# A change to a kernel

A Trainium2 kernel in Tile. Each change is traced through the code before it is run; then its result is given, and at the end why.

## The inputs

From the reference program:

~~~python
kernel_name = 'mk_gnn_preln_d1_gnn_r32_7f1e64'
_drawn_inputs = setup_inputs
def setup_inputs(seed: int=0):
    np.random.seed(seed)
    _w = jnp.asarray
    def _rec_inputs():
        import jax
        import jax.numpy as jnp
        _gk = jax.random.key(seed)
        x = -0.0003929 + 0.9999 * jax.random.normal(jax.random.fold_in(_gk, 1), (512, 1024), jnp.float32)
        _s = jax.random.randint(jax.random.fold_in(_gk, 2), (4096,), 0, 512, jnp.int32)
        _d = jax.random.randint(jax.random.fold_in(_gk, 3), (4096,), 0, 512, jnp.int32)
        _loop = jnp.arange(512, dtype=jnp.int32)
        src = jnp.concatenate([_s, _d, _loop])
        dst = jnp.concatenate([_d, _s, _loop])
        _o = jnp.argsort(dst, stable=True)
        src = src[_o]
        dst = dst[_o]
        return (x, src, dst)
    x, src, dst = _rec_inputs()
    def _L0_gnn_setup():
        import jax, jax.numpy as jnp
        import numpy as np
        NH, NO = (128, 384)
        N = NH + NO
        E_HH, E_OO, E_HO = (256, 1280, 512)
        E = E_HH + E_OO + E_HO
        D = 1024
        key = jax.random.key(seed)
        ks = jax.random.split(key, 12)
        w = lambda k, s: jax.random.normal(k, s, jnp.float32) * 0.02
        return {'n_f': jax.random.normal(ks[0], (N, D), jnp.float32), 'W_hh': w(ks[1], (2 * D, D)), 'b_hh': jnp.zeros((D,), jnp.float32), 'W_oo': w(ks[2], (2 * D, D)), 'b_oo': jnp.zeros((D,), jnp.float32), 'W_ho': w(ks[3], (2 * D, D)), 'b_ho': jnp.zeros((D,), jnp.float32), 'W_a': w(ks[4], (D, 1)), 'b_a': jnp.zeros((1,), jnp.float32), 'W_hn': w(ks[5], (2 * D, D)), 'b_hn': jnp.zeros((D,), jnp.float32), 'W_on': w(ks[6], (2 * D, D)), 'b_on': jnp.zeros((D,), jnp.float32), 'edge_src': jax.random.randint(ks[7], (E,), 0, N, jnp.int32), 'edge_dst': jax.random.randint(ks[8], (E,), 0, N, jnp.int32)}
    _L0_gnn_all = _L0_gnn_setup()
    _L0_gnn_in = {k: v for k, v in _L0_gnn_all.items() if k in ('W_hh', 'b_hh', 'W_oo', 'b_oo', 'W_ho', 'b_ho', 'W_a', 'b_a', 'W_hn', 'b_hn', 'W_on', 'b_on')}
    del _L0_gnn_all
    return {'x': x, 'src': src, 'dst': dst, 'L0_gnn_W_hh': _L0_gnn_in['W_hh'], 'L0_gnn_b_hh': _L0_gnn_in['b_hh'], 'L0_gnn_W_oo': _L0_gnn_in['W_oo'], 'L0_gnn_b_oo': _L0_gnn_in['b_oo'], 'L0_gnn_W_ho': _L0_gnn_in['W_ho'], 'L0_gnn_b_ho': _L0_gnn_in['b_ho'], 'L0_gnn_W_a': _L0_gnn_in['W_a'], 'L0_gnn_b_a': _L0_gnn_in['b_a'], 'L0_gnn_W_hn': _L0_gnn_in['W_hn'], 'L0_gnn_b_hn': _L0_gnn_in['b_hn'], 'L0_gnn_W_on': _L0_gnn_in['W_on'], 'L0_gnn_b_on': _L0_gnn_in['b_on']}
def setup_inputs(seed=0):
    import zlib
    import numpy as np
    out = dict(_drawn_inputs(seed))
    spreads = {'L0_gnn_b_hh': (0.0, 2.0),
     'L0_gnn_b_oo': (0.0, 2.0),
     'L0_gnn_b_ho': (0.0, 0.8),
     'L0_gnn_b_hn': (0.0, 0.1),
     'L0_gnn_b_on': (0.0, 0.1)}
    factors = {'L0_gnn_W_hh': 8.0, 'L0_gnn_W_oo': 8.0, 'L0_gnn_W_ho': 6.667, 'L0_gnn_W_a': 6.285}
    for name, (base, spread) in spreads.items():
        noise = np.random.default_rng([zlib.crc32(name.encode()), seed]).standard_normal(out[name].shape)
        drawn = base * np.exp(spread * noise) if base else spread * noise
        out[name] = jnp.asarray(drawn.astype(out[name].dtype))
    for name, factor in factors.items():
        out[name] = (out[name] * factor).astype(out[name].dtype)
    return out
~~~

## The kernel

This version passes the check below.

~~~python
from collections import deque
from contextlib import ExitStack
import concourse.bass as bass
import concourse.tile as tile
from concourse import bass_isa, mybir
from concourse._compat import with_exitstack
from concourse.masks import make_identity
F32 = mybir.dt.float32
F32R = mybir.dt.float32r
BF16 = mybir.dt.bfloat16
F16 = mybir.dt.float16
I32 = mybir.dt.int32
AF = mybir.ActivationFunctionType
ALU = mybir.AluOpType
AX = mybir.AxisListType
PSUM = bass.MemoryType.PSUM
TCARGS = dict(schedule_with_timeline_sim=True)
LOW = -1.0e38
EPS = 1e-5
NPIECE = 16
LEAD = -1.0
GATHER = 3.0
BWAIT = 2.0
MAT_AFTER = 12.0
EDGE_COST = 2.8
STEP = 0.648
UP = 2.0 ** 15
FIRST_POOL = (2,)
ZONE_POOL = [(1, 2, 3)] * 17
def layernorm_relu(nc, pool, xt, out, tag):
    P, D = xt.shape
    st = pool.tile([P, 2, 6], F32, name=f"{tag}_st")
    for c in range(2):
        nc.vector.bn_stats(out=st[:, c], in_=xt[:, c * (D // 2):(c + 1) * (D // 2)])
    mv = pool.tile([P, 2], F32, name=f"{tag}_mv")
    nc.vector.bn_aggr(out=mv, in_=st)
    v = pool.tile([P, 4], F32, name=f"{tag}_rs")
    nc.vector.tensor_scalar(v[:, 0:1], mv[:, 1:2], EPS, None, op0=ALU.add)
    nc.scalar.activation(v[:, 3:4], v[:, 0:1], AF.Sqrt)
    nc.vector.reciprocal(v[:, 1:2], v[:, 3:4])
    nc.vector.tensor_tensor(v[:, 2:3], v[:, 1:2], v[:, 1:2], ALU.mult)
    nc.vector.tensor_scalar(v[:, 2:3], v[:, 2:3], v[:, 0:1], -0.5, op0=ALU.mult, op1=ALU.mult)
    nc.vector.tensor_scalar(v[:, 2:3], v[:, 2:3], 1.5, v[:, 1:2], op0=ALU.add, op1=ALU.mult)
    nc.vector.tensor_scalar(v[:, 3:4], mv[:, 0:1], v[:, 2:3], -1.0, op0=ALU.mult, op1=ALU.mult)
    nc.scalar.activation(out, xt, AF.Relu, bias=v[:, 3:4], scale=v[:, 2:3])
def general_path(tc, x, src, dst, W, b, w_a, b_a, out):
    nc = tc.nc
    N, D = x.shape
    P = 128
    KD = D // P
    MT = N // P
    NT = src.shape[0] // P
    H = 512
    NH = D // H
    types = [("hh", 0, 2), ("oo", 2, 12), ("ho", 12, NT)]
    kinds = {}
    for t, lo, hi in types:
        for j in range(lo, hi):
            kinds[j] = t
    with ExitStack() as ctx:
        cp = ctx.enter_context(tc.tile_pool(name="ge_c", bufs=1))
        wp = ctx.enter_context(tc.tile_pool(name="ge_w", bufs=1))
        wk = ctx.enter_context(tc.tile_pool(name="ge_k", bufs=2))
        ps = ctx.enter_context(tc.tile_pool(name="ge_p", bufs=2, space=PSUM))
        pa = ctx.enter_context(tc.tile_pool(name="ge_a", bufs=1, space=PSUM))
        ident = cp.tile([P, P], F32, name="ge_ident")
        make_identity(nc, ident)
        ones = cp.tile([1, P], F32, name="ge_ones")
        nc.vector.memset(ones, 1.0)
        onec = cp.tile([P, 1], F32, name="ge_onec")
        nc.vector.memset(onec, 1.0)
        iota = cp.tile([P, N], F32, name="ge_iota")
        nc.gpsimd.iota(iota, pattern=[[1, N]], base=0, channel_multiplier=0,
                       allow_small_or_imprecise_dtypes=True)
        wab = cp.tile([P, D], F32, name="ge_wa")
        nc.sync.dma_start(out=wab, in_=w_a.rearrange("d o -> o d").to_broadcast([P, D]))
        bab = cp.tile([P, 1], F32, name="ge_ba")
        nc.sync.dma_start(out=bab, in_=b_a[None, :].to_broadcast([P, 1]))
        idx = {}
        for name, ap in (("s", src), ("d", dst)):
            row_i = wk.tile([NT, P], I32, name=f"ge_{name}ri")
            nc.sync.dma_start(out=row_i, in_=ap.rearrange("(j p) -> j p", p=P))
            row = wk.tile([NT, P], F32, name=f"ge_{name}r")
            nc.vector.tensor_copy(row, row_i)
            pt = ps.tile([P, H], F32, name="ge_mm")
            nc.tensor.transpose(pt[:, :NT], row, ident[:NT, :NT])
            f = cp.tile([P, NT], F32, name=f"ge_{name}f")
            nc.vector.tensor_copy(f, pt[:, :NT])
            i = cp.tile([P, NT], I32, name=f"ge_{name}i")
            nc.vector.tensor_copy(i, f)
            idx[name] = (f, i)
        src_f, src_i = idx["s"]
        dst_f, dst_i = idx["d"]
        h = cp.tile([P, MT, D], F32, name="ge_h")
        hT = cp.tile([P, KD, N], F32, name="ge_hT")
        for m in range(MT):
            xt = wk.tile([P, D], F32, name="ge_x")
            nc.sync.dma_start(out=xt, in_=x[m * P:(m + 1) * P])
            layernorm_relu(nc, wk, xt, h[:, m], "ge")
            for k in range(KD):
                pt = ps.tile([P, H], F32, name="ge_mm")
                nc.tensor.transpose(pt[:, :P], h[:, m, k * P:(k + 1) * P], ident)
                nc.scalar.copy(hT[:, k, m * P:(m + 1) * P], pt[:, :P])
        def half_product(lhsT, w_top, bias, put, ms):
            for n in range(NH):
                wt = wp.tile([P, KD, H], F32, name="ge_wt")
                nc.sync.dma_start(
                    out=wt, in_=w_top[:, n * H:(n + 1) * H].rearrange("(k p) n -> p k n", p=P))
                if bias is not None:
                    bt = wk.tile([1, H], F32, name="ge_bt")
                    nc.sync.dma_start(out=bt, in_=bias[None, n * H:(n + 1) * H])
                for m in ms:
                    pt = ps.tile([P, H], F32, name="ge_mm")
                    for k in range(KD):
                        nc.tensor.matmul(pt, lhsT[:, k, m * P:(m + 1) * P], wt[:, k], start=(k == 0),
                                         stop=(k == KD - 1 and bias is None))
                    if bias is not None:
                        nc.tensor.matmul(pt, ones, bt, start=False, stop=True)
                    put(m, n, pt)
        tabs = {}
        for t, _, _ in types:
            for part in range(2):
                tab = tc.dram_tile([N, D], F32, name=f"ge_t_{t}{part}")
                tabs[t, part] = tab
                def put(m, n, pt, tab=tab):
                    o = wk.tile([P, H], F32, name="ge_o")
                    nc.scalar.copy(o, pt)
                    nc.scalar.dma_start(out=tab[m * P:(m + 1) * P, n * H:(n + 1) * H], in_=o)
                half_product(hT, W[t][part * D:(part + 1) * D], b[t] if part else None, put, range(MT))
        L = cp.tile([P, NT], F32, name="ge_L")
        R = cp.tile([P, N], F32, name="ge_R")
        nc.vector.memset(R, LOW)
        for j in range(NT):
            a = wk.tile([P, D], F32, name="ge_ga")
            nc.gpsimd.indirect_dma_start(out=a, out_offset=None, in_=tabs[kinds[j], 0],
                                         in_offset=bass.IndirectOffsetOnAxis(ap=src_i[:, j:j + 1], axis=0))
            c = wk.tile([P, D], F32, name="ge_gb")
            nc.gpsimd.indirect_dma_start(out=c, out_offset=None, in_=tabs[kinds[j], 1],
                                         in_offset=bass.IndirectOffsetOnAxis(ap=dst_i[:, j:j + 1], axis=0))
            nc.vector.tensor_tensor(a, a, c, ALU.add)
            nc.vector.scalar_tensor_tensor(c, a, 0.0, wab, op0=ALU.max, op1=ALU.mult,
                                           accum_out=L[:, j:j + 1])
            nc.vector.tensor_tensor(L[:, j:j + 1], L[:, j:j + 1], bab, ALU.add)
            pen = wk.tile([P, N], F32, name="ge_pen")
            nc.vector.tensor_scalar(pen, iota, dst_f[:, j:j + 1], LOW, op0=ALU.not_equal, op1=ALU.mult)
            nc.vector.scalar_tensor_tensor(R, pen, L[:, j:j + 1], R, op0=ALU.add, op1=ALU.max)
        M = cp.tile([P, N], F32, name="ge_M")
        nc.gpsimd.partition_all_reduce(M, R, P, bass_isa.ReduceOp.max)
        nc.vector.tensor_scalar(M, M, LOW / 2, None, op0=ALU.max)
        mat_ps = pa.tile([P, MT, N], F32, name="ge_mat")
        for j in range(NT):
            pen = wk.tile([P, N], F32, name="ge_pen")
            nc.vector.tensor_scalar(pen, iota, dst_f[:, j:j + 1], LOW, op0=ALU.not_equal, op1=ALU.mult)
            nc.vector.scalar_tensor_tensor(pen, pen, L[:, j:j + 1], M, op0=ALU.add, op1=ALU.subtract)
            ex = wk.tile([P, N], F32, name="ge_ex")
            nc.scalar.activation(ex, pen, AF.Exp)
            oh = wk.tile([P, N], F32, name="ge_oh")
            nc.vector.tensor_scalar(oh, iota, src_f[:, j:j + 1], None, op0=ALU.is_equal)
            for s in range(MT):
                nc.tensor.matmul(mat_ps[:, s], oh[:, s * P:(s + 1) * P], ex, start=(j == 0), stop=(j == NT - 1))
        mat = cp.tile([P, MT, N], F32, name="ge_mats")
        for s in range(MT):
            nc.vector.tensor_copy(mat[:, s], mat_ps[:, s])
        rden = cp.tile([P, MT], F32, name="ge_rden")
        for m in range(MT):
            pt = ps.tile([P, H], F32, name="ge_mm")
            for s in range(MT):
                nc.tensor.matmul(pt[:, :1], mat[:, s, m * P:(m + 1) * P], onec, start=(s == 0), stop=(s == MT - 1))
            nc.vector.tensor_scalar(rden[:, m:m + 1], pt[:, :1], 0.5, None, op0=ALU.max)
        nc.vector.reciprocal(rden, rden)
        zT = cp.tile([P, KD, N], F32, name="ge_zT")
        for k in range(KD):
            pt = ps.tile([P, H], F32, name="ge_mm")
            for s in range(MT):
                nc.tensor.matmul(pt, h[:, s, k * P:(k + 1) * P], mat[:, s], start=(s == 0), stop=(s == MT - 1))
            nc.vector.tensor_copy(zT[:, k], pt)
        top = cp.tile([P, MT, D], F32, name="ge_top")
        for t, ms in (("hn", range(0, 1)), ("on", range(1, MT))):
            def put_top(m, n, pt):
                nc.scalar.copy(top[:, m, n * H:(n + 1) * H], pt)
            half_product(hT, W[t][:D], b[t], put_top, ms)
            def put_out(m, n, pt):
                cols = slice(n * H, (n + 1) * H)
                o = wk.tile([P, H], F32, name="ge_o")
                nc.vector.scalar_tensor_tensor(o, pt, rden[:, m:m + 1], top[:, m, cols],
                                               op0=ALU.mult, op1=ALU.add)
                xt = wk.tile([P, H], F32, name="ge_xo")
                nc.sync.dma_start(out=xt, in_=x[m * P:(m + 1) * P, cols])
                nc.vector.scalar_tensor_tensor(o, o, 0.0, xt, op0=ALU.max, op1=ALU.add)
                nc.scalar.dma_start(out=out[m * P:(m + 1) * P, cols], in_=o)
            half_product(zT, W[t][D:], None, put_out, ms)
def fast_path(tc, x, src, dst, W, b, w_a, b_a, out):
    nc = tc.nc
    N, D = x.shape
    P = 128
    KD = D // P
    MT = N // P
    NT = src.shape[0] // P
    H = 512
    NH = D // H
    WD = 64
    groups = [("hh", 0, 2)] + [("oo", 2 + 5 * i, 7 + 5 * i) for i in range(2)] + \
             [("ho", 12 + 7 * i, 19 + 7 * i) for i in range(8)]
    NG = len(groups)
    GM = 7
    first = {"hh": 0, "oo": 1, "ho": 3}
    BI = {t: i for i, t in enumerate(b)}
    ctx = ExitStack()
    with ctx:
        pool = lambda name, bufs, **k: ctx.enter_context(tc.tile_pool(name=name, bufs=bufs, **k))
        cp = pool("c", 1)
        wp = pool("w", NPIECE)
        rp = pool("raw", 3)
        big = pool("big", 1)
        pd = pool("pd", 2, space=PSUM)
        pe = pool("pe", 3, space=PSUM)
        h_tab = tc.dram_tile([N, D], F32, name="h_tab")
        top_tab = tc.dram_tile([N, D], F32, name="top_tab")
        g_tab = tc.dram_tile([N, D], F32, name="g_tab")
        dst_row = tc.dram_tile([NT, P], F16, name="dst_row")
        a_tab = {("ho", n): tc.dram_tile([N, H], F32, name=f"a_ho{n}") for n in range(NH)}
        a_oo = tc.dram_tile([N, D], F32, name="a_oo")
        for n in range(NH):
            a_tab["oo", n] = a_oo[:, n * H:(n + 1) * H]
        class Unit:
            def __init__(self, rows, on_pool, pool):
                self.rows, self.on_pool, self.pool = rows, on_pool, pool
                self.raw, self.halves = {}, ({}, {})
            def place(self, s, i):
                return self.pool[s](i) if isinstance(self.pool, list) else self.pool.tile([P, 2, H], F32R, name="piece")
            def load(self, i, spare=False):
                self.raw[i] = (wp if spare else rp).tile([P, 2, H], F32, name="piece" if spare else "raw")
                nc.sync.dma_start(out=self.raw[i], in_=self.rows(i))
            def hi(self, i):
                hi = self.place(0, i)
                nc.scalar.copy(hi, self.raw[i])
                self.halves[0][i] = hi
            def lo(self, i):
                lo = self.place(1, i)
                eng = nc.gpsimd if i in self.on_pool else nc.vector
                eng.tensor_tensor(lo, self.raw[i], self.halves[0][i].bitcast(F32), ALU.subtract)
                self.halves[1][i] = lo
        def load_unit(rows, on_pool, pool=None, defer=False, count=KD // 2):
            u = Unit(rows, on_pool, pool or wp)
            if defer:
                return u
            for i in range(count):
                u.load(i)
                u.hi(i)
                u.lo(i)
            return u.halves
        def load_w(t, part, n, on_pool, pool=None, defer=False):
            w = W[t][part * D:(part + 1) * D, n * H:(n + 1) * H].rearrange("(i k p) n -> i p k n", k=2, p=P)
            return load_unit(lambda i: w[i], on_pool, pool, defer)
        def product(pt, lh, ll, unit, start=True, stop=True):
            his, los = unit
            for k in range(KD):
                s = start and k == 0
                nc.tensor.matmul(pt, lh(k), his[k // 2][:, k % 2], start=s, stop=False)
                nc.tensor.matmul(pt, lh(k), los[k // 2][:, k % 2], start=False, stop=False)
                nc.tensor.matmul(pt, ll(k), his[k // 2][:, k % 2], start=False, stop=(stop and k == KD - 1))
                yield STEP
        ctx.enter_context(tc.manual_schedule(engines={mybir.EngineType.PE}))
        unit = {}
        DVE, ACT = mybir.EngineType.DVE, mybir.EngineType.Activation
        prep = tc.manual_schedule(engines={DVE, ACT, mybir.EngineType.SP})
        prep.__enter__()
        rows = {}
        for name, ap in (("d", dst), ("s", src)):
            r = cp.tile([NT, P], I32, name=f"{name}_ri")
            nc.scalar.dma_start(out=r, in_=ap.rearrange("(j p) -> j p", p=P))
            rows[name] = r
        xts = [wp.tile([P, D], F32, name="piece") for _ in range(MT)]
        def load_x(m):
            nc.sync.dma_start(out=xts[m], in_=x[m * P:(m + 1) * P])
        load_x(0)
        ident = cp.tile([P, P], F32, name="ident")
        make_identity(nc, ident)
        iota_n = cp.tile([P, N], F16, name="iota_n")
        nc.gpsimd.iota(iota_n, pattern=[[1, N]], base=0, channel_multiplier=0, allow_small_or_imprecise_dtypes=True)
        iota = cp.tile([P, WD], F32, name="iota")
        nc.gpsimd.iota(iota, pattern=[[1, WD]], base=0, channel_multiplier=0, allow_small_or_imprecise_dtypes=True)
        pmod = cp.tile([P, 1], F32, name="pmod")
        nc.gpsimd.iota(pmod, pattern=[[0, 1]], base=0, channel_multiplier=1, allow_small_or_imprecise_dtypes=True)
        M_row = cp.tile([P, N], F32, name="M_row")
        mat = cp.tile([P, MT, N], F32, name="mat")
        nc.gpsimd.memset(mat, 0.0)
        L = cp.tile([P, NH, NT], F32, name="L")
        hTh = big.tile([P, KD, N], F32R, name="hTh")
        hTl = big.tile([P, KD, N], F32R, name="hTl")
        mv = cp.tile([P, MT, 2], F32, name="mv")
        st = cp.tile([P, MT, 2, 6], F32, name="st")
        v = cp.tile([P, MT, 4], F32, name="v")
        hs_nat = [None] * MT
        nc.vector.memset(v, 1.0)
        nc.scalar.activation(v[:, 0, 3:4], v[:, 0, 0:1], AF.Sqrt)
        nc.vector.memset(M_row, LOW / 2)
        nc.vector.memset(L[:, 1], 0.0)
        bhl = cp.tile([WD, D], F32R, name="bhl")
        nc.vector.memset(bhl.bitcast(F32), 0.0)
        over = cp.tile([P, 1], F32, name="over")
        nc.vector.tensor_scalar(over, pmod, float(WD), -float(WD), op0=ALU.is_ge, op1=ALU.mult)
        nc.vector.tensor_tensor(pmod, pmod, over, ALU.add)
        row32 = cp.tile([WD, 1], F32, name="row32")
        nc.vector.tensor_scalar(row32, pmod[0:WD], 32.0, -32.0, op0=ALU.is_ge, op1=ALU.mult)
        nc.vector.tensor_tensor(row32, row32, pmod[0:WD], ALU.add)
        def stats(m):
            for c in range(2):
                nc.vector.bn_stats(out=st[:, m, c], in_=xts[m][:, c * H:(c + 1) * H])
            nc.vector.bn_aggr(out=mv[:, m], in_=st[:, m])
        def root(ms):
            nc.vector.tensor_scalar(v[:, ms, 0], mv[:, ms, 1], EPS, None, op0=ALU.add)
            nc.scalar.activation(v[:, ms, 3], v[:, ms, 0], AF.Sqrt)
        def scale(ms):
            nc.vector.reciprocal(v[:, ms, 1], v[:, ms, 3])
            nc.vector.tensor_tensor(v[:, ms, 2], v[:, ms, 1], v[:, ms, 1], ALU.mult)
            nc.vector.scalar_tensor_tensor(v[:, ms, 2], v[:, ms, 2], -0.5, v[:, ms, 0], op0=ALU.mult, op1=ALU.mult)
            nc.vector.scalar_tensor_tensor(v[:, ms, 2], v[:, ms, 2], 1.5, v[:, ms, 1], op0=ALU.add, op1=ALU.mult)
            nc.vector.scalar_tensor_tensor(v[:, ms, 3], mv[:, ms, 0], -1.0, v[:, ms, 2], op0=ALU.mult, op1=ALU.mult)
        def normalize(m, parts=1):
            h = wp.tile([P, D], F32, name="piece")
            w = D // parts
            for i in range(parts):
                nc.scalar.activation(h[:, i * w:(i + 1) * w], xts[m][:, i * w:(i + 1) * w], AF.Relu,
                                     bias=v[:, m, 3:4], scale=v[:, m, 2:3])
            nc.gpsimd.dma_start(out=h_tab[m * P:(m + 1) * P], in_=h)
            hs_nat[m] = h
        def transpose_half(m, c):
            pt = pe.tile([P, 2, 4, P], F32, name="pe")[:, 0]
            for i in range(4):
                nc.tensor.transpose(pt[:, i], hs_nat[m][:, (4 * c + i) * P:(4 * c + i + 1) * P], ident)
            hi = hTh[:, 4 * c:4 * c + 4, m * P:(m + 1) * P]
            nc.scalar.copy(hi, pt)
            nc.vector.tensor_tensor(hTl[:, 4 * c:4 * c + 4, m * P:(m + 1) * P], pt, hi.bitcast(F32), ALU.subtract)
        w0 = load_w("ho", 0, 0, FIRST_POOL, defer=True)
        w0.load(0)
        rf = {}
        for name in ("d", "s"):
            rf[name] = cp.tile([NT, P], F32, name=f"{name}_rf")
        nc.vector.tensor_copy(rf["d"], rows["d"])
        d16 = cp.tile([NT, P], F16, name="d16")
        nc.vector.tensor_copy(d16, rows["d"])
        nc.scalar.dma_start(out=dst_row, in_=d16)
        mnx = cp.tile([NT, 2], F32, name="mnx")
        nc.vector.tensor_reduce(mnx[:, 0:1], rf["d"], axis=AX.X, op=ALU.min)
        nc.vector.tensor_reduce(mnx[:, 1:2], rf["d"], axis=AX.X, op=ALU.max)
        load_x(1)
        w0.load(1)
        w0.load(2)
        w0.load(3, spare=True)
        load_x(2)
        load_x(3)
        NB = len(b)
        braw = wp.tile([NB, D], F32, name="piece")
        for t, i in BI.items():
            nc.sync.dma_start(out=braw[i:i + 1], in_=b[t][None, :])
        wab = cp.tile([P, D], F32, name="wab")
        nc.sync.dma_start(out=wab, in_=w_a.rearrange("d o -> o d").to_broadcast([P, D]))
        bab = cp.tile([P, 1], F32, name="bab")
        nc.sync.dma_start(out=bab, in_=b_a[None, :].to_broadcast([P, 1]))
        stats(0)
        root(slice(0, 1))
        nc.vector.tensor_copy(rf["s"], rows["s"])
        pti = pe.tile([P, 2, 4, P], F32, name="pe")[:, 0]
        nc.tensor.transpose(pti[:, 0, :NT], rf["d"], ident[:NT, :NT])
        nc.tensor.transpose(pti[:, 1, :NT], rf["s"], ident[:NT, :NT])
        for i in range(2):
            nc.tensor.matmul(pti[:, 2 + i, :NT], mnx[:, i:i + 1].to_broadcast([NT, P]), ident[:NT, :NT],
                             start=True, stop=True)
        scale(slice(0, 1))
        w0.hi(0)
        normalize(0, 2)
        w0.hi(1)
        w0.lo(0)
        stats(1)
        transpose_half(0, 0)
        transpose_half(0, 1)
        w0.hi(2)
        w0.lo(1)
        root(slice(1, 2))
        scale(slice(1, 2))
        w0.lo(2)
        w0.hi(3)
        w0.lo(3)
        normalize(1)
        stats(2)
        stats(3)
        root(slice(2, MT))
        unit["ho", 0, 0] = w0.halves
        dst_f = cp.tile([P, NT], F32, name="dst_f")
        src_f = cp.tile([P, NT], F32, name="src_f")
        src_i = cp.tile([P, NT], I32, name="src_i")
        mm = cp.tile([P, 2, NT], F32, name="mm")
        base = cp.tile([P, NG], F32, name="base")
        last = cp.tile([P, NG], F32, name="last")
        flag = cp.tile([P, 1], F32, name="flag")
        ints = cp.tile([1, NG + 1], I32, name="ints")
        flag_d = tc.dram_tile([1, 1], I32, name="flag_d")
        npwin = cp.tile([P, NG], F32, name="npwin")
        rel = cp.tile([P, NT], F32, name="rel")
        regs = []
        def by_group(x):
            return [(g0, ng, x[..., j0:j0 + ng * nt].rearrange(
                ("p a (g t)" if len(x.shape) == 3 else "p (g t)") + " -> " +
                ("p a g t" if len(x.shape) == 3 else "p g t"), t=nt))
                for g0, ng, j0, nt in ((0, 1, 0, 2), (1, 2, 2, 5), (3, 8, 12, 7))]
        def group_windows():
            nc.vector.tensor_copy(mm, pti[:, 2:4, :NT])
            nc.vector.tensor_copy(src_f, pti[:, 1, :NT])
            for g0, ng, m in by_group(mm):
                nc.vector.tensor_reduce(base[:, g0:g0 + ng], m[:, 0], axis=AX.X, op=ALU.min)
                nc.vector.tensor_reduce(last[:, g0:g0 + ng], m[:, 1], axis=AX.X, op=ALU.max)
            nc.vector.tensor_scalar(base, base, float(N - WD), None, op0=ALU.min)
            nc.vector.tensor_copy(src_i, src_f)
            nc.vector.tensor_tensor(last, last, base, ALU.subtract)
            nc.vector.tensor_copy(ints[:, :NG], base[0:1])
            nc.vector.tensor_reduce(flag, last, axis=AX.X, op=ALU.max)
            nc.vector.tensor_scalar(npwin, base, pmod, -1.0, op0=ALU.add, op1=ALU.mult)
            nc.vector.tensor_scalar(flag, flag, float(WD), None, op0=ALU.is_ge)
            nc.vector.tensor_copy(dst_f, pti[:, 0, :NT])
            nc.vector.tensor_copy(ints[:, NG:NG + 1], flag[0:1])
            nc.gpsimd.dma_start(out=flag_d, in_=ints[:, NG:NG + 1])
            for (g0, ng, r), (_, _, d) in zip(by_group(rel), by_group(dst_f)):
                nc.vector.tensor_tensor(r, d, base[:, g0:g0 + ng, None].to_broadcast(list(r.shape)), ALU.subtract)
        def group_registers():
            regs.extend(nc.values_load(ints[0:1, g:g + 1], engines=[DVE, ACT], min_val=0, max_val=N - WD,
                                       skip_runtime_bounds_check_because="the value is clamped to its range on chip")
                        for g in range(NG))
        sel = cp.tile([WD, NB, P], F32R, name="sel")
        def bias_operands():
            nc.scalar.copy(bhl[0:NB], braw)
            for i in range(NB):
                nc.vector.tensor_scalar(sel[:, i], row32.to_broadcast([WD, P]), float(i), None, op0=ALU.is_equal)
            nc.vector.tensor_tensor(bhl[32:32 + NB], braw, bhl[0:NB].bitcast(F32), ALU.subtract)
        def add_bias(pt, t, n, M=P, start=True, stop=False):
            nc.tensor.matmul(pt, sel[:, BI[t], :M], bhl[:, n * H:(n + 1) * H], start=start, stop=stop)
        ectx = ExitStack()
        with ectx:
            epool = lambda name, bufs: ectx.enter_context(tc.tile_pool(name=name, bufs=bufs))
            ap_ = epool("A", 3)
            tp = epool("t", 1)
            NB_WIN = 8
            bp = epool("B", NB_WIN)
            made, left = [], {}
            hwp = epool("hw", 2)
            op = epool("o", 2)
            sp = epool("s", 1)
            qp = epool("q", 4)
            clock = {"pe": 0.0, "dve": 0.0, "pool": 0.0}
            pe_free, a_free = deque([0.0] * 3), deque([0.0] * 3)
            early = set()
            later, queue, bw, hw, ohT, ended, waiting = [], deque(), {}, {}, {}, set(), []
            def put_off(after, f, since="pe"):
                later.append((max(clock["pe"], clock[since]) + after, f))
            def charge(engine, cost):
                clock[engine] = max(clock["pe"], clock[engine]) + cost
            def take_psum():
                clock["pe"] = max(clock["pe"], pe_free.popleft())
            def edge_work(pe, dve, gathers):
                take_psum()
                clock["pool"] = max(clock["pool"], a_free.popleft()) + 1.04 * gathers
                clock["pe"] += pe
                clock["dve"] = max(clock["dve"], clock["pe"] + 0.3, clock["pool"] + GATHER) + dve
                a_free.append(clock["dve"] - dve / 2)
                pe_free.append(clock["dve"])
            def take():
                queue.popleft()[0]()
            def between():
                while True:
                    due = [x for x in later if x[0] <= clock["pe"]]
                    if due:
                        later.remove(due[0])
                        due[0][1]()
                    elif queue and max(pe_free[0], queue[0][1]) <= clock["pe"] + LEAD:
                        take()
                    else:
                        return
            def run(steps):
                for cost in steps:
                    clock["pe"] += cost
                    between()
            def windows(g0, ng, n):
                if (g0, n) in early:
                    return hw[g0]
                if g0 >= first["ho"] or n == 0:
                    lt = []
                    for s, hT in enumerate((hTh, hTl)):
                        w = hwp.tile([P, KD, P], F32R, name=f"hw{s}")
                        for i in range(ng):
                            nc.scalar.copy(w[:, :, i * WD:(i + 1) * WD],
                                           hT[:, :, bass.ds(regs[g0 + i], WD)].bitcast(F32))
                        lt.append(w)
                    hw[g0] = lt
                return hw[g0]
            def window_product(t, n, g0, ng):
                M = ng * WD
                lt = windows(g0, ng, n)
                pt = pd.tile([P, H], F32, name="pd")
                add_bias(pt[:M], t, n, M)
                yield from product(pt[:M], lambda k: lt[0][:, k, :M], lambda k: lt[1][:, k, :M], unit[t, 1, n],
                                   start=False)
                half = [slice(i * WD, (i + 1) * WD) for i in range(2)]
                for i in range(ng):
                    made.append((g0 + i, n))
                    while len(made) > NB_WIN and left[made[-1 - NB_WIN]] > 0:
                        take()
                    left[g0 + i, n] = groups[g0 + i][2] - groups[g0 + i][1]
                    w = bp.tile([P, H], F32R, name="bw")
                    nc.scalar.copy(w[half[i]], pt[half[i]])
                    bw[g0 + i, n] = w
                    nc.vector.tensor_tensor(w[half[1 - i]], pt[half[i]], w[half[i]].bitcast(F32), ALU.subtract)
                    charge("dve", 0.6)
                    if t == "ho" or (t == "oo" and n == NH - 1):
                        push(g0 + i, n)
            def node_product(tab, t, part, n, m, bias=False):
                pt = pd.tile([P, H], F32, name="pd")
                if bias:
                    add_bias(pt, t, n)
                yield from product(pt, lambda k: hTh[:, k, m * P:(m + 1) * P], lambda k: hTl[:, k, m * P:(m + 1) * P],
                                   unit[t, part, n], start=not bias)
                o = tp.tile([P, H], F32, name="to")
                nc.scalar.copy(o, pt)
                nc.sync.dma_start(out=tab[m * P:(m + 1) * P], in_=o)
            def onehot_T(g, j, n):
                t, j0, j1 = groups[g]
                if (g, n) not in ohT:
                    k = (j1 - j0) * P
                    r = op.tile([P, GM * P], F16, name="dstb", bufs=1)
                    nc.sync.dma_start(out=r[:, :k], in_=dst_row[j0:j1].rearrange("(o j) p -> o (j p)", o=1)
                                      .to_broadcast([P, k]))
                    o = op.tile([P, GM * P], F32R, name="ohT")
                    nc.scalar.activation(r[:, :k], r[:, :k], AF.Abs, bias=npwin[:, g:g + 1])
                    nc.scalar.activation(o[:, :k], r[:, :k], AF.Relu, bias=1.0, scale=-1.0)
                    ohT[g, n] = o
                return ohT[g, n][:, (j - j0) * P:(j - j0 + 1) * P]
            def score(pt, cols, j, n):
                nc.vector.scalar_tensor_tensor(pt, pt, 0.0, wab[:, cols], op0=ALU.max, op1=ALU.mult,
                                               accum_out=L[:, n, j:j + 1])
            def gather(a, tab, j):
                nc.gpsimd.indirect_dma_start(out=a, out_offset=None, in_=tab,
                                             in_offset=bass.IndirectOffsetOnAxis(ap=src_i[:, j:j + 1], axis=0))
            def edges_ho(pair, n):
                a = ap_.tile([P, 2, H], F32, name="A")
                pt = pe.tile([P, 2, H], F32, name="pe")
                for i, (g, j) in enumerate(pair):
                    gather(a[:, i], a_tab["ho", n], j)
                for i, (g, j) in enumerate(pair):
                    nc.tensor.matmul(pt[:, i], onehot_T(g, j, n), bw[g, n], start=True, stop=True)
                    left[g, n] -= 1
                edge_work(0.43, EDGE_COST, 2)
                nc.vector.tensor_tensor(pt, pt, a, ALU.add)
                for i, (g, j) in enumerate(pair):
                    score(pt[:, i], slice(n * H, (n + 1) * H), j, n)
            def edges_oo(g, j):
                a = ap_.tile([P, 2, H], F32, name="A")
                pt = pe.tile([P, 2, H], F32, name="pe")
                gather(a.rearrange("p k n -> p (k n)"), a_oo, j)
                for n in range(NH):
                    nc.tensor.matmul(pt[:, n], onehot_T(g, j, 0), bw[g, n], start=True, stop=True)
                    left[g, n] -= 1
                edge_work(0.43, EDGE_COST, 1)
                nc.vector.tensor_tensor(pt, pt, a, ALU.add)
                score(pt.rearrange("p k n -> p (k n)"), slice(0, D), j, 0)
            def product_hh(n):
                pt = pe.tile([P, 2, H], F32, name="pe")
                take_psum()
                pe_free.append(clock["pe"] + 13.0)
                for j in range(2):
                    e = slice(j * P, (j + 1) * P)
                    yield from product(pt[:, j], lambda k: hs[0][k // 4][:, k % 4, e],
                                       lambda k: hs[1][k // 4][:, k % 4, e], unit["hh", 0, n], stop=False)
                    nc.tensor.matmul(pt[:, j], onehot_T(0, j, 0), bw[0, n], start=False, stop=True)
                    left[0, n] -= 1
                for j in range(2):
                    score(pt[:, j], slice(n * H, (n + 1) * H), j, n)
                charge("dve", 1.2)
                if n == NH - 1:
                    finish(0)
            def softmax(g):
                t, j0, j1 = groups[g]
                nt = j1 - j0
                win = bass.ds(regs[g], WD)
                Lg = sp.tile([P, GM], F32, name="Lg")
                nc.vector.scalar_tensor_tensor(Lg[:, :nt], L[:, 0, j0:j1], bab, L[:, 1, j0:j1], op0=ALU.add, op1=ALU.add)
                pen = sp.tile([P, GM, WD], F32, name="pen")
                nc.vector.tensor_tensor(pen[:, :nt], iota[:, None, :].to_broadcast([P, nt, WD]),
                                        rel[:, j0:j1, None].to_broadcast([P, nt, WD]), ALU.not_equal)
                T = sp.tile([P, GM, WD], F32, name="T", bufs=2)
                for i in range(nt):
                    nc.scalar.activation(T[:, i], pen[:, i], AF.Identity, bias=Lg[:, i:i + 1], scale=LOW)
                mx = sp.tile([P, WD], F32, name="mx")
                nc.vector.tensor_reduce(mx, T[:, :nt].rearrange("p t w -> p w t"), axis=AX.X, op=ALU.max)
                mg = sp.tile([P, WD], F32, name="mg")
                nc.gpsimd.partition_all_reduce(mg, mx, P, bass_isa.ReduceOp.max)
                nc.vector.tensor_tensor(mg, mg, M_row[:, win], ALU.max)
                fac = sp.tile([P, WD], F32, name="fac", bufs=2)
                nc.vector.tensor_tensor(fac, M_row[:, win], mg, ALU.subtract)
                nc.scalar.activation(fac, fac, AF.Exp)
                nc.vector.tensor_copy(M_row[:, win], mg)
                nc.vector.tensor_tensor(T[:, :nt], T[:, :nt], mg[:, None, :].to_broadcast([P, nt, WD]), ALU.subtract)
                nc.scalar.activation(T[:, :nt], T[:, :nt], AF.Exp)
                parts = sp.tile([P, GM, 2, WD], F16, name="parts", bufs=2)
                nc.scalar.activation(parts[:, :nt, 0], T[:, :nt], AF.Copy, scale=UP)
                nc.vector.scalar_tensor_tensor(parts[:, :nt, 1], T[:, :nt], UP, parts[:, :nt, 0],
                                               op0=ALU.mult, op1=ALU.subtract)
                oh = []
                for j in range(j0, j1):
                    o = qp.tile([P, N], F16, name="oh", bufs=GM)
                    nc.vector.tensor_scalar(o, iota_n, src_f[:, j:j + 1], None, op0=ALU.is_equal)
                    oh.append(o)
                return oh, parts, fac
            def spread(g, oh, parts, fac):
                t, j0, j1 = groups[g]
                nt = j1 - j0
                win = bass.ds(regs[g], WD)
                pt = pe.tile([P, 2, MT, 2 * WD], F32, name="pe")[:, 0]
                take_psum()
                for s in range(MT):
                    for i in range(nt):
                        nc.tensor.matmul(pt[:, s], oh[i][:, s * P:(s + 1) * P],
                                         parts[:, i].rearrange("p k w -> p (k w)"), start=(i == 0), stop=(i == nt - 1))
                mw = mat[:, :, win]
                nc.vector.tensor_tensor(mw, mw, fac[:, None, :].to_broadcast([P, MT, WD]), ALU.mult)
                for i in range(2):
                    nc.vector.tensor_tensor(mw, mw, pt[:, :, i * WD:(i + 1) * WD], ALU.add)
                clock["pe"] += 0.066 * MT * nt
                charge("dve", 1.1)
                pe_free.append(clock["dve"])
            def finish(g):
                args = softmax(g)
                charge("dve", 0.6 + 0.54 * (groups[g][2] - groups[g][1]))
                put_off(MAT_AFTER, lambda: spread(g, *args), since="dve")
            def push(g, n):
                t, j0, j1 = groups[g]
                ready = clock["pe"] + BWAIT
                for j in range(j0, j1):
                    if t == "oo":
                        queue.append((lambda g=g, j=j: edges_oo(g, j), ready))
                        continue
                    waiting.append((g, j))
                    if len(waiting) == 2:
                        queue.append((lambda p=tuple(waiting), n=n: edges_ho(p, n), ready))
                        if n == NH - 1:
                            for q, _ in waiting:
                                if q not in ended and (q < g or j == j1 - 1):
                                    ended.add(q)
                                    queue.append((lambda q=q: finish(q), 0.0))
                        waiting.clear()
                if t == "oo":
                    queue.append((lambda g=g: finish(g), 0.0))
            def hh_sources():
                hsrc, out_ = [], ([], [])
                for j in range(2):
                    hg = ap_.tile([P, D], F32, name="A")
                    gather(hg, h_tab, j)
                    hsrc.append(hg)
                for c in range(2):
                    for s in range(2):
                        out_[s].append(hwp.tile([P, 4, 2 * P], F32R, name=f"hw{s}"))
                def transpose(c, j):
                    pt = pe.tile([P, 2, 4, P], F32, name="pe")[:, 0]
                    take_psum()
                    pe_free.append(clock["pe"] + 2.0)
                    for k in range(4):
                        nc.tensor.transpose(pt[:, k], hsrc[j][:, (4 * c + k) * P:(4 * c + k + 1) * P], ident)
                    hi = out_[0][c][:, :, j * P:(j + 1) * P]
                    nc.scalar.copy(hi, pt)
                    nc.vector.tensor_tensor(out_[1][c][:, :, j * P:(j + 1) * P], pt, hi.bitcast(F32), ALU.subtract)
                for i in range(4):
                    put_off(5.0 + 1.5 * i, lambda i=i: transpose(i // 2, i % 2))
                return out_
            plan = [("ho", 0, 0), ("ho", 1, 0), ("ho", 0, 1), ("hn", 0, 0), ("on", 0, 0), ("ho", 1, 1), ("oo", 0, 0), ("oo", 0, 1), ("on", 1, 0), ("hh", 1, 0), ("hh", 1, 1), ("hh", 0, 0), ("hh", 0, 1), ("oo", 1, 0), ("oo", 1, 1), ("on", 1, 1), ("hn", 0, 1), ("on", 0, 1)]
            cols = [slice(n * H, (n + 1) * H) for n in range(NH)]
            bottoms = {}
            def first_steps(u):
                def pieces(i):
                    u.hi(i)
                    u.lo(i)
                    if i == 0:
                        u.load(3)
                def first_windows():
                    windows(first["ho"], 2, 0)
                    early.add((first["ho"], 0))
                def close():
                    prep.__exit__(None, None, None)
                    tc.no_sync_barrier()
                for m, k, f in (
                        (0, 5, lambda: transpose_half(1, 0)), (0, 6, lambda: transpose_half(1, 1)),
                        (0, 7, lambda: scale(slice(2, MT))), (0, 7, lambda: normalize(2)),
                        (0, 7, lambda: normalize(3)), (1, 1, group_windows), (1, 2, bias_operands),
                        (1, 4, lambda: transpose_half(2, 0)), (1, 5, lambda: transpose_half(2, 1)),
                        (1, 5, lambda: pieces(0)), (1, 7, lambda: pieces(1)), (2, 2, group_registers),
                        (2, 2, lambda: pieces(2)), (2, 4, lambda: transpose_half(3, 0)),
                        (2, 5, lambda: transpose_half(3, 1)), (2, 6, lambda: pieces(3)), (3, 2, first_windows),
                        (3, 7, close)):
                    put_off(STEP * (KD * m + k + 0.5), f)
            hu = None
            for i, (t, part, n) in enumerate(plan):
                if i == plan.index(("hh", 1, 1)):
                    hs = hh_sources()
                if i == 0:
                    u = load_w(*plan[1], ZONE_POOL[0], defer=True)
                    for j in range(3):
                        u.load(j)
                    first_steps(u)
                    unit[plan[1]] = u.halves
                elif i + 1 < len(plan):
                    unit[plan[i + 1]] = load_w(*plan[i + 1], ZONE_POOL[i])
                    for j in range(KD // 2):
                        eng, cost = ("pool", 2.3) if j in ZONE_POOL[i] else ("dve", 1.14)
                        put_off(1.0 + 2.0 * j, lambda eng=eng, cost=cost: charge(eng, cost))
                if t in ("hn", "on") and part == 0:
                    for m in (range(0, 1) if t == "hn" else range(1, MT)):
                        run(node_product(top_tab[:, cols[n]], t, 0, n, m, bias=True))
                elif t == "on":
                    for m in range(MT):
                        run(node_product(g_tab[:, cols[n]], t, 1, n, m))
                elif t == "hh" and part == 0:
                    run(product_hh(n))
                elif part == 0:
                    for m in range(MT):
                        run(node_product(a_tab[t, n], t, 0, n, m))
                else:
                    ng = sum(1 for g in groups if g[0] == t)
                    for g0 in range(0, ng, 2):
                        run(window_product(t, n, first[t] + g0, min(2, ng - g0)))
            while queue or later:
                clock["pe"] += 0.5
                between()
            print("FREE", tile.free_sbuf_bytes_per_partition(tc), clock)
        fp = ctx.enter_context(tc.tile_pool(name="f", bufs=3))
        mp = ctx.enter_context(tc.tile_pool(name="m", bufs=1))
        w2 = ctx.enter_context(tc.tile_pool(name="w2", bufs=8))
        matr = ([], [])
        for s in range(MT):
            hi = mp.tile([P, N], F32R, name=f"mh{s}")
            lo = mp.tile([P, N], F32R, name=f"ml{s}")
            nc.scalar.copy(hi, mat[:, s])
            nc.vector.tensor_tensor(lo, mat[:, s], hi.bitcast(F32), ALU.subtract)
            matr[0].append(hi)
            matr[1].append(lo)
        gu = {n: load_unit(lambda i: g_tab[2 * i * P:2 * (i + 1) * P, cols[n]].rearrange("(s p) n -> p s n", p=P),
                           (1,), count=2) for n in range(NH)}
        hu = load_unit(lambda i: h_tab[i * P:(i + 1) * P].rearrange("p (k n) -> p k n", k=2), (1, 3))
        whole = [big.tile([P, KD, H], F32R, name=name) for name in ("hTh", "hTl")]
        bot = [load_w("hn", 1, 0, (1, 3), [lambda i, w=w: w[:, 2 * i:2 * i + 2] for w in whole]),
               load_w("hn", 1, 1, (1, 3), w2)]
        onec = cp.tile([P, 1], F32, name="onec")
        nc.vector.memset(onec, 1.0)
        rden = cp.tile([P, MT], F32, name="rden")
        def end(m, n, pt):
            tt = fp.tile([P, H], F32, name="tt")
            nc.sync.dma_start(out=tt, in_=top_tab[m * P:(m + 1) * P, cols[n]])
            xt = fp.tile([P, H], F32, name="xt")
            nc.sync.dma_start(out=xt, in_=x[m * P:(m + 1) * P, cols[n]])
            nc.vector.scalar_tensor_tensor(tt, pt, rden[:, m:m + 1], tt, op0=ALU.mult, op1=ALU.add)
            nc.vector.scalar_tensor_tensor(tt, tt, 0.0, xt, op0=ALU.max, op1=ALU.add)
            nc.sync.dma_start(out=out[m * P:(m + 1) * P, cols[n]], in_=tt)
        def gathered(pt, m, unit, at):
            w = slice(m * P, (m + 1) * P)
            for s in range(MT):
                hi, lo = (at(half, s) for half in unit)
                nc.tensor.matmul(pt, matr[0][s][:, w], hi, start=(s == 0), stop=False)
                nc.tensor.matmul(pt, matr[0][s][:, w], lo, start=False, stop=False)
                nc.tensor.matmul(pt, matr[1][s][:, w], hi, start=False, stop=(s == MT - 1))
        def object_nodes(n):
            for m in range(1, MT):
                pt = pd.tile([P, H], F32, name="pd")
                gathered(pt, m, gu[n], lambda half, s: half[s // 2][:, s % 2])
                if n == 0 and m == 1:
                    ptr = pe.tile([P, 2, H], F32, name="pe")
                    for i in range(MT):
                        for s in range(MT):
                            nc.tensor.matmul(ptr[:, 0, i:i + 1], mat[:, s, i * P:(i + 1) * P], onec,
                                             start=(s == 0), stop=(s == MT - 1))
                    nc.vector.tensor_scalar(rden, ptr[:, 0, :MT], UP / 2, None, op0=ALU.max)
                    nc.vector.reciprocal(rden, rden)
                end(m, n, pt)
        object_nodes(0)
        z = wp.tile([P, D], F32, name="piece")
        pt = pe.tile([P, 2, H], F32, name="pe")
        for n in range(NH):
            gathered(pt[:, n], 0, hu, lambda half, s: half[s][:, n])
            nc.scalar.copy(z[:, cols[n]], pt[:, n])
        object_nodes(1)
        zTh = mp.tile([P, KD, P], F32R, name="zTh")
        zTl = mp.tile([P, KD, P], F32R, name="zTl")
        for c in range(2):
            pt = pe.tile([P, 2, 4, P], F32, name="pe")[:, 0]
            for i in range(4):
                nc.tensor.transpose(pt[:, i], z[:, (4 * c + i) * P:(4 * c + i + 1) * P], ident)
            nc.scalar.copy(zTh[:, 4 * c:4 * c + 4], pt)
            nc.vector.tensor_tensor(zTl[:, 4 * c:4 * c + 4], pt, zTh[:, 4 * c:4 * c + 4].bitcast(F32), ALU.subtract)
        for n in range(NH):
            pt = pd.tile([P, H], F32, name="pd")
            run(product(pt, lambda k: zTh[:, k], lambda k: zTl[:, k], bot[n]))
            end(0, n, pt)
    return flag_d
@with_exitstack
def gnn_kernel(ctx, tc, x, src, dst, W_hh, b_hh, W_oo, b_oo, W_ho, b_ho, W_a, b_a, W_hn, b_hn, W_on, b_on, out):
    W = {"hh": W_hh, "oo": W_oo, "ho": W_ho, "hn": W_hn, "on": W_on}
    b = {"hh": b_hh, "oo": b_oo, "ho": b_ho, "hn": b_hn, "on": b_on}
    flag_d = fast_path(tc, x, src, dst, W, b, W_a, b_a, out)
    nc = tc.nc
    fc = ctx.enter_context(tc.tile_pool(name="flag", bufs=1))
    fl = fc.tile([1, 1], I32, name="fl")
    nc.sync.dma_start(out=fl, in_=flag_d)
    wide = nc.values_load(fl[0:1, 0:1], min_val=0, max_val=1,
                          skip_runtime_bounds_check_because="the value is a comparison's")
    with tc.If(wide != 0):
        general_path(tc, x, src, dst, W, b, W_a, b_a, out)
_INS = ["x", "src", "dst", "L0_gnn_W_hh", "L0_gnn_b_hh", "L0_gnn_W_oo", "L0_gnn_b_oo", "L0_gnn_W_ho", "L0_gnn_b_ho",
        "L0_gnn_W_a", "L0_gnn_b_a", "L0_gnn_W_hn", "L0_gnn_b_hn", "L0_gnn_W_on", "L0_gnn_b_on"]
_OUTS = [((512, 1024), "float32")]
def kernel(**inputs):
    import numpy as _np
    import concourse.bacc as _bacc
    from concourse.bass_utils import run_bass_kernel_spmd as _run
    nc = _bacc.Bacc("TRN2", target_bir_lowering=False, num_devices=1)
    arrays, args = {}, []
    for name in _INS:
        a = _np.ascontiguousarray(inputs[name])
        n = f"in_{name}_dram"
        args.append(nc.dram_tensor(n, a.shape, mybir.dt.from_np(a.dtype), kind="ExternalInput").ap())
        arrays[n] = a
    for i, (shape, dt) in enumerate(_OUTS):
        args.append(nc.dram_tensor(f"out_{i}_dram", shape, mybir.dt.from_np(_np.dtype(dt)),
                                   kind="ExternalOutput").ap())
    with tile.TileContext(nc, **TCARGS) as tc:
        gnn_kernel(tc, *args)
    if not nc.is_finalized():
        nc.finalize()
    r = _run(nc, [arrays], core_ids=[0])
    return r.results[0]["out_0_dram"]
~~~

## The check

Each version is built for the chip and then run in the instruction-level simulator with its race detector on. The run must end, and the outputs must be finite and agree with the reference within bounds. A version can fail by a data race, a semaphore race, a deadlock, NaN or inf, wrong values, a read of memory that it has not written, or a refusal by the build. The simulator fills memory that was never written with NaN and refuses most reads of bytes that still belong to an earlier tile. Tile gives a tile its slot at its first write; tiles of one tag take their slots in the order in which the code first writes them, while other ready work may be reordered; a deadlock over slots is found when the kernel is built.

## Change 1, to the kernel above

~~~diff
--- before.py
+++ after.py
@@ -387,7 +387,6 @@
         stats(3)
         root(slice(2, MT))
         unit["ho", 0, 0] = w0.halves
-        dst_f = cp.tile([P, NT], F32, name="dst_f")
         src_f = cp.tile([P, NT], F32, name="src_f")
         src_i = cp.tile([P, NT], I32, name="src_i")
         mm = cp.tile([P, 2, NT], F32, name="mm")
@@ -417,10 +416,9 @@
             nc.vector.tensor_reduce(flag, last, axis=AX.X, op=ALU.max)
             nc.vector.tensor_scalar(npwin, base, pmod, -1.0, op0=ALU.add, op1=ALU.mult)
             nc.vector.tensor_scalar(flag, flag, float(WD), None, op0=ALU.is_ge)
-            nc.vector.tensor_copy(dst_f, pti[:, 0, :NT])
             nc.vector.tensor_copy(ints[:, NG:NG + 1], flag[0:1])
             nc.gpsimd.dma_start(out=flag_d, in_=ints[:, NG:NG + 1])
-            for (g0, ng, r), (_, _, d) in zip(by_group(rel), by_group(dst_f)):
+            for (g0, ng, r), (_, _, d) in zip(by_group(rel), by_group(pti[:, 0, :NT])):
                 nc.vector.tensor_tensor(r, d, base[:, g0:g0 + ng, None].to_broadcast(list(r.shape)), ALU.subtract)
         def group_registers():
             regs.extend(nc.values_load(ints[0:1, g:g + 1], engines=[DVE, ACT], min_val=0, max_val=N - WD,
@@ -658,9 +656,7 @@
                     for s in range(2):
                         out_[s].append(hwp.tile([P, 4, 2 * P], F32R, name=f"hw{s}"))
                 def transpose(c, j):
-                    pt = pe.tile([P, 2, 4, P], F32, name="pe")[:, 0]
-                    take_psum()
-                    pe_free.append(clock["pe"] + 2.0)
+                    pt = pd.tile([P, 4, P], F32, name="pd")
                     for k in range(4):
                         nc.tensor.transpose(pt[:, k], hsrc[j][:, (4 * c + k) * P:(4 * c + k + 1) * P], ident)
                     hi = out_[0][c][:, :, j * P:(j + 1) * P]
~~~

### Trace

1. The hunks, in order.
 - `dst_f = cp.tile([P, NT], ...)` goes: 68 fp32 (272 bytes, padded to 288) per partition are freed in `c`.
 - In `group_windows` the copy into `dst_f` goes, and the subtraction filling `rel` takes its first operand from PSUM, `pti[:, 0, :NT]`.
 - In `hh_sources`, `transpose` takes a `[P, 4, P]` tile of tag `pd` instead of half a `pe` tile, and drops `take_psum()` and `pe_free.append(clock["pe"] + 2.0)`.

2. Is `dst_f` still read in `fast_path`? Its only uses were the removed copy and the `by_group(dst_f)` argument. `onehot_T` uses `npwin` and `softmax` uses `rel`; `general_path` makes its own. No dangling name.

3. Shapes: NT = 8704/128 = 68. `pti[:, 0, :NT]` has two dimensions, so `by_group` takes "p (g t) -> p g t": columns 0:2 as [P,1,2], 2:12 as [P,2,5], 12:68 as [P,8,7]. These match `rel`'s groups. The other input, broadcast `base`, is in SBUF. The Trainium skill's PSUM page allows VectorE one tensor input from PSUM, so the operand is legal; fp32 alignment holds.

4. Are those PSUM bytes intact? `nc.tensor.transpose(pti[:, 0, :NT], rf["d"], ...)` writes them. The two matmuls with `start=True` use columns of `pti[:, 2]` and `pti[:, 3]`; a start clears bits, not data. No DVE instruction writes `pti`. The values are the integers that the copy took.

5. Does holding `pti` longer block `pe`? Its earlier readers, such as the copy into `mm`, were already in `group_windows`. `transpose_half(1, 0)` and `(1, 1)` come before that and cycle through the other slots, which `transpose_half(0, ...)` releases. Only a few DVE instructions are added to the hold, and they need `base`, written earlier on DVE. The next claimant, `transpose_half(2, 0)`, follows at step (1, 4). No cycle.

6. PSUM space: `pe` is 3 x 4 KiB = 6 banks, `pd` 2 x 2 KiB = 2 banks. `[P, 4, P]` fp32 is 2048 bytes, one bank, so the total stays 8. `pt[:, k]` is [P, P] and `hi` is [P, 4, P], as before.

7. Can `pd` deadlock? The first transpose may fall inside the (hh, 1, 1) `window_product`, whose `pt` holds one slot. The transpose takes the other, held before by (hh, 1, 0), whose evictions are already traced. Its readers, the ACT copy and DVE subtraction, need an `hw0`/`hw1` slot: the c = 0 pair takes the older one, from the last ho window. The c = 1 pair needs the hh window's slot, released at the end of the product. Transpose 2 (due +8.0) inside the product would only occupy the spare bank; a cycle needs transpose 3 (due +9.5) inside too. The product is 8 x 0.648 = 5.18 plus about two edges of 0.43, perhaps a spread of 1.85: short of 9.5 typically. The removed `take_psum` takes away clock jumps, moving further from that case.

8. Are sources transposed before `product_hh` reads them? Dues are +5.0, +6.5, +8.0, +9.5. With no extra work, (hh, 1, 1) ends at 5.18, so transpose 0 is emitted. `product_hh` then reads `hs[0][1]` at k = 4, j = 0, at 5.18 + 2.59 = 7.78, before +8.0: an unwritten read, if nothing adds 0.23.

9. What adds it? The ho work from plan entries 1 and 5 is 56 pair edges at 2.8 on DVE = 157, plus eight finishes of 4.38 and the lo pieces, near 240; the PE reaches entry 10 near 190. So the queue is still full. One edge adds 0.43; if none is taken for that long, `pe_free[0]` likely lies ahead, and then `product_hh`'s own `take_psum()` jumps the clock. The forced `take()` for group 4's windows can add more. Either way k = 4 likely comes past 8.0. For j = 1, the reads start 5.18 after the start of `product_hh`, past 9.5. This rests on an estimated clock.

10. `pe_free` length: one pop and one append are dropped together, so it stays 3. The slots that edges use are now modelled without the transposes, which no longer use `pe`.

11. Forecast: a pass. The riskiest access is `hs[0][1]` in `product_hh`; `take_psum()` at its head, with the edge backlog, closes it. A read of unwritten data, then a slot deadlock, are the remaining risks.

Verdict before the run: it passes the check (chance of passing: 83 in 100).

### Result

The version deadlocked.

~~~text
DeadlockException: Deadlock detected!
Tile dstb_3123 (needed by I-3124, InstDMACopy from kernel.py::527) is waiting for a slot of tag 'dstb' (without tag= or offset=, a tile's tag is its name) of pool 'o' (bufs=1); all of that tag's slots are held by dstb_2876.
Tile ohT_2878 (needed by I-2880, InstActivation from kernel.py::531) is waiting for a slot of tag 'ohT' (without tag= or offset=, a tile's tag is its name) of pool 'o' (bufs=2); all of that tag's slots are held by ohT_2550, ohT_2805.
Tile oh_2854 (needed by I-2855, InstTensorScalarPtr from kernel.py::607) is waiting for a slot of tag 'oh' (without tag= or offset=, a tile's tag is its name) of pool 'q' (bufs=7); all of that tag's slots are held by oh_2586, oh_2588, oh_2590, oh_2592, oh_2594, oh_2596, oh_2598.
Tile pen_3044 (needed by I-3045, InstTensorTensor from kernel.py::584) is waiting for a slot of tag 'pen' (without tag= or offset=, a tile's tag is its name) of pool 's' (bufs=1); all of that tag's slots are held by pen_2830.
Tile hw0_2626 (needed by I-2733, InstTensorCopy from kernel.py::663) is waiting for a slot of tag 'hw0' (without tag= or offset=, a tile's tag is its name) of pool 'hw' (bufs=2); all of that tag's slots are held by hw0_2499, hw0_2624.
Tile pd_2741 (needed by I-2742, InstMatmult from kernel.py::661) is waiting for a slot of tag 'pd' (without tag= or offset=, a tile's tag is its name) of pool 'pd' (bufs=2); all of that tag's slots are held by pd_2652, pd_2728.
Tile piece_2774 (needed by I-2775, InstTensorCopy from kernel.py::236) is waiting for a slot of tag 'piece' (without tag= or offset=, a tile's tag is its name) of pool 'w' (bufs=16); all of that tag's slots are held by piece_2495, piece_2497, piece_2630, piece_2632, piece_2636, piece_2638, piece_2642, piece_2644, piece_2648, piece_2650, piece_2756, piece_2758, piece_2762, piece_2764, piece_2768, piece_2770.
[cut]
~~~

## Trying a fix

Step 7 found this cycle and dismissed it. `pd_2741` is transpose 3; `pd_2728` (transpose 2) waits for `hw0_2626`, whose slot `hw0_2499` frees only after the window product in `pd_2652`. Both c = 1 transposes must be queued on the PE behind that product.

~~~diff
--- before.py
+++ after.py
@@ -663,7 +663,7 @@
                     nc.scalar.copy(hi, pt)
                     nc.vector.tensor_tensor(out_[1][c][:, :, j * P:(j + 1) * P], pt, hi.bitcast(F32), ALU.subtract)
-                for i in range(4):
-                    put_off(5.0 + 1.5 * i, lambda i=i: transpose(i // 2, i % 2))
-                return out_
+                for i in range(2):
+                    put_off(5.0 + 1.5 * i, lambda i=i: transpose(0, i))
+                return (*out_, transpose)
             plan = [("ho", 0, 0), ("ho", 1, 0), ("ho", 0, 1), ("hn", 0, 0), ("on", 0, 0), ("ho", 1, 1), ("oo", 0, 0), ("oo", 0, 1), ("on", 1, 0), ("hh", 1, 0), ("hh", 1, 1), ("hh", 0, 0), ("hh", 0, 1), ("oo", 1, 0), ("oo", 1, 1), ("on", 1, 1), ("hn", 0, 1), ("on", 0, 1)]
             cols = [slice(n * H, (n + 1) * H) for n in range(NH)]
@@ -713,4 +713,7 @@
                         run(node_product(g_tab[:, cols[n]], t, 1, n, m))
                 elif t == "hh" and part == 0:
+                    if n == 0:
+                        for j in range(2):
+                            hs[2](1, j)
                     run(product_hh(n))
                 elif part == 0:
~~~

The c = 1 transposes now follow every matmul that reads the hh window, so `hw0` and `hw1` can free their slots, and they precede `product_hh`, which closes step 8's unwritten read too. The two gathered `A` tiles are held somewhat longer, leaving one slot for edges meanwhile; each edge's DVE add frees it for the next. No space is added. A later deadlock hidden by this one is the main risk. Chance of passing: 86 in 100.

The patched version passed the check.

The pass confirms the patch: it cures the cycle for the check (the patched version was not run on a chip). "Both c = 1 transposes must be queued" is too strong: by step 7, transpose 2 inside the product only occupies the spare bank, so holding back transpose 3 alone would also break this cycle (not run). Given up is the placing of both by their due times; the change's `pd` use stays.

## Why change 1 failed

The rule comes from the code and the message: a slot is freed only after its last reader, and PE, under `tc.manual_schedule`, keeps the written order, so a reader queued behind the waiter never runs. Before the change the plan and the due times were the same, but the transposes used `pe`, three slots, none held by the window product.

On a chip. The build stops while the instructions are being ordered, so no program exists and nothing reaches a chip.

The trace in hindsight. Step 7's "short of 9.5 typically" was false for this build: it rested on an estimated clock with "about two edges", and "moving further from that case" was unchecked. `spread` still calls `take_psum()`, which can raise `clock["pe"]` to `pe_free`, and adds up to 1.85 per call. Step 9 itself counted on a jump of that kind, at the head of `product_hh`. Step 11 was false in its turn: it named the access to `hs[0][1]` as the riskiest and put a slot deadlock after it.

The ids show the margin: two k-steps fit between transposes 2 and 3, and one likely remained after transpose 3. So 9.5 was reached after about 7 x 0.648 = 4.54 of product time, with at least about 5 from other work. The two slots in `pool("pd", 2, space=PSUM)` and `epool("hw", 2)` and the PE order already showed that safety depended on that clock alone.

Step 8's unwritten read no longer depends on it for c = 1: the patched version writes both c = 1 transposes directly before `product_hh(0)`. The c = 0 pair keeps dues of 5.0 and 6.5. The product alone takes 5.18, and the j = 1 reads start a further 5.18 after `product_hh` begins, so both are written in time.

To carry over. When deferred PE work moves to the PSUM tag that an open accumulation holds, count that tag's slots with every deferred item falling inside the accumulation, and check whether the evictions wait for a slot that the same accumulation frees. A hand estimate of the emission clock does not rule such a cycle out.
